# Quantised inverted-bottleneck convolution with squeeze-excite, then a two-layer Mamba block

A Trainium2 kernel in Tile, and a series of changes to it. Each change is traced through the code, then its result is given.

The first phase loops over 32 images: TensorE expands the channels, the nine depthwise taps run on TensorE or VectorE by channel tile, and the gated projection plus residual is stored to `x1d`. The second phase walks 256 units (128 chunks of 784 columns, two layers); `prepare` normalises and projects a unit, `decay`, `inject` and `scan` run 24 steps per unit, and `finish` projects the result to the second layer's `seq1` or to `pred`. Each step of `prepare` and `finish` carries a time, and the dictionaries `todo` and `early` turn those times into program order under `tc.manual_schedule()`. Tile adds the semaphore waits and hands out slots by tag, while deltas, inputs and B/C rows pass through DRAM tiles to be broadcast across partitions. The last phase turns the collected `stats` into a batch norm and adds the result to `x1d`.

## The inputs

The reference program's inputs, by name, type and shape:

~~~text
x: float32 [32, 96, 56, 56]
L0_conv_w1: float32 [576, 96, 1, 1]
L0_conv_g1: float32 [576]
L0_conv_b1: float32 [576]
L0_conv_m1: float32 [576]
L0_conv_v1: float32 [576]
L0_conv_w2: float32 [576, 1, 3, 3]
L0_conv_g2: float32 [576]
L0_conv_b2: float32 [576]
L0_conv_m2: float32 [576]
L0_conv_v2: float32 [576]
L0_conv_se_w1: float32 [24, 576, 1, 1]
L0_conv_se_b1: float32 [24]
L0_conv_se_w2: float32 [576, 24, 1, 1]
L0_conv_se_b2: float32 [576]
L0_conv_w3: float32 [96, 576, 1, 1]
L0_conv_g3: float32 [96]
L0_conv_b3: float32 [96]
L0_conv_m3: float32 [96]
L0_conv_v3: float32 [96]
L1_conv_ln_g: float32 [2, 96]
L1_conv_ln_b: float32 [2, 96]
L1_conv_in_w: float32 [2, 96, 384]
L1_conv_conv_w: float32 [2, 192, 4]
L1_conv_conv_b: float32 [2, 192]
L1_conv_xproj_w: float32 [2, 192, 38]
L1_conv_dt_w: float32 [2, 6, 192]
L1_conv_dt_b: float32 [2, 192]
L1_conv_A_log: float32 [2, 192, 16]
L1_conv_Dp: float32 [2, 192]
L1_conv_out_w: float32 [2, 192, 96]
L1_conv_gp_w: float32 [96, 96]
L1_conv_gp_b: float32 [96]
L1_conv_fus_w: float32 [96, 192]
L1_conv_fus_b: float32 [96]
L1_conv_bn_g: float32 [96]
L1_conv_bn_b: float32 [96]
~~~

## The kernel

This version passes the check below.

~~~python
import math
from contextlib import ExitStack
import numpy as np
import concourse.bass as bass
import concourse.tile as tile
from concourse import bass_isa, mybir
from concourse._compat import with_exitstack
from concourse.masks import make_identity
F32 = mybir.dt.float32
AF = mybir.ActivationFunctionType
ALU = mybir.AluOpType
AX = mybir.AxisListType
PSUM = bass.MemoryType.PSUM
DRAM = bass.MemoryType.DRAM
EPS = 1e-5
B, C, H, W = 32, 96, 56, 56
L = H * W
HID, RED = 576, 24
NCT = 5
CTP = [128, 128, 128, 128, 64]
NL, NS, DIN, RANK, KC = 2, 16, 192, 6, 4
LC = 784
HB = LC // 2
LP = 512
NQ = L // LC
RB = HB // W
DG = 8
DB, SN = 32, 4
SG = NS // SN
NB = DIN // 64
NT = 2 * NB * SG
TK = 112
NK = LC // TK
ROUND = 12582912.0
PE_TILES = (0, 1)
FOLD = NCT - 1
SEEN = [(ct, r) for ct in PE_TILES for r in range(4)] + [(ct, 0) for ct in range(NCT) if ct not in PE_TILES]
NSEE = len(SEEN)
G1, B1, M1, V1, G2, B2, M2, V2, SEB2, TAP = 0, 1, 2, 3, 4, 5, 6, 7, 8, 9
NHP = TAP + 9
G3, B3, M3, V3, GPB, FUSB, BNG, BNB, LNG, LNB = 0, 1, 2, 3, 4, 5, 6, 7, 8, 10
NCP = 12
@with_exitstack
def conv_mamba_kernel(ctx, tc, a, out):
    nc = tc.nc
    v, s, g, pe, sp = nc.vector, nc.scalar, nc.gpsimd, nc.tensor, nc.sync
    const = ctx.enter_context(tc.tile_pool(name="const", bufs=1))
    dram = ctx.enter_context(tc.tile_pool(name="dram", bufs=1, space=DRAM))
    def halves(ap):
        return ap.rearrange("p (a l) -> p a l", a=2)
    x1d = [dram.tile([C, L], F32, name=f"x1d{b}", tag=f"x1d{b}") for b in range(B)]
    pred = [dram.tile([C, L], F32, name=f"pred{b}", tag=f"pred{b}") for b in range(B)]
    def load(name, shape):
        t = const.tile(list(shape), F32, name=name, tag=name)
        sp.dma_start(t, a[name])
        return t
    cp = load("cp", [C, NCP])
    epsc = const.tile([128, 1], F32, name="epsc", tag="epsc")
    v.memset(epsc, EPS)
    gpw = load("gpw", [C, C])
    fusw = load("fusw", [C, 2, C])
    g2 = const.tile([C, B], F32, name="g2", tag="g2")
    stats = const.tile([C, B * NQ * 2, 6], F32, name="stats", tag="stats")
    def bn_fold(pool, gam, bet, mean, var, p, n, name):
        inv = pool.tile([p, n], F32, name=f"inv{name}", tag=f"inv{name}")
        sh = pool.tile([p, n], F32, name=f"sh{name}", tag=f"sh{name}")
        s.activation(inv, var, AF.Sqrt, bias=epsc[:p])
        v.reciprocal(inv, inv)
        v.tensor_mul(inv, inv, gam)
        v.tensor_mul(sh, mean, inv)
        v.tensor_sub(sh, bet, sh)
        return inv, sh
    with ExitStack() as ph:
        wts = ph.enter_context(tc.tile_pool(name="l0w", bufs=1))
        small = ph.enter_context(tc.tile_pool(name="l0s", bufs=2))
        xin = ph.enter_context(tc.tile_pool(name="l0x", bufs=3))
        hp3 = ph.enter_context(tc.tile_pool(name="l0hp", bufs=1))
        hid = ph.enter_context(tc.tile_pool(name="l0h", bufs=13))
        xo = ph.enter_context(tc.tile_pool(name="l0o", bufs=2))
        dps = ph.enter_context(tc.tile_pool(name="l0d", bufs=4, space=PSUM))
        mm = ph.enter_context(tc.tile_pool(name="mm", bufs=2, space=PSUM))
        def banks(name):
            return mm.tile([128, 2, 512], F32, name=name, tag="mm")
        def loadw(name, shape):
            t = wts.tile(list(shape), F32, name=name, tag=name)
            sp.dma_start(t, a[name])
            return t
        def wtile(name, shape):
            return wts.tile(list(shape), F32, name=name, tag=name)
        hp = loadw("hp", [128, NCT, NHP])
        w1 = loadw("w1", [C, HID])
        w3 = loadw("w3", [128, NCT, C])
        sew1 = loadw("sew1", [128, NCT, RED])
        sew2 = loadw("sew2", [RED, NCT, 128])
        seb1 = loadw("seb1", [RED, 1])
        def fake_quant(w, p, shape, name):
            mx = small.tile([p, 1], F32, name=f"mx{name}", tag=f"mx{name}", bufs=1)
            sc = small.tile([p, 1], F32, name=f"sc{name}", tag=f"sc{name}", bufs=1)
            rs = small.tile([p, 1], F32, name=f"rs{name}", tag=f"rs{name}", bufs=1)
            q = small.tile([p, *shape], F32, name=f"q{name}", tag=f"q{name}", bufs=1)
            axis = AX.X if len(shape) == 1 else AX.XY
            v.tensor_reduce(mx, w, axis, ALU.max, apply_absolute_value=True)
            g.partition_all_reduce(sc, mx, p, bass_isa.ReduceOp.max)
            v.tensor_scalar(sc, sc, 1.0 / 127.0, None, ALU.mult)
            v.reciprocal(rs, sc)
            v.tensor_scalar(q, w, rs, None, ALU.mult)
            v.tensor_scalar(q, q, ROUND, ROUND, ALU.add, ALU.subtract)
            v.tensor_scalar(q, q, sc, None, ALU.mult)
            v.tensor_sub(q, q, w)
            v.tensor_add(w, w, q)
        fake_quant(w1, C, [HID], "w1")
        fake_quant(hp[:, :, TAP : TAP + 9], 128, [NCT, 9], "w2")
        fake_quant(w3, 128, [NCT, C], "w3")
        inv1, sh1 = bn_fold(wts, hp[:, :, G1], hp[:, :, B1], hp[:, :, M1], hp[:, :, V1], 128, NCT, "1")
        inv2, sh2 = bn_fold(wts, hp[:, :, G2], hp[:, :, B2], hp[:, :, M2], hp[:, :, V2], 128, NCT, "2")
        inv3, sh3 = bn_fold(wts, cp[:, G3 : G3 + 1], cp[:, B3 : B3 + 1], cp[:, M3 : M3 + 1], cp[:, V3 : V3 + 1], C, 1, "3")
        def turned(name, t, shape):
            to = wtile(name, [128, NSEE, *shape])
            for e, (ct, r) in enumerate(SEEN):
                if ct == FOLD:
                    parts = [(slice(h * 64, h * 64 + 64), slice(0, 64)) for h in range(2)]
                elif r == 0:
                    parts = [(slice(0, 128), slice(0, 128))]
                else:
                    parts = [
                        (slice(q * 32, q * 32 + 32), slice((q - r) % 4 * 32, (q - r) % 4 * 32 + 32)) for q in range(4)
                    ]
                for rows, src in parts:
                    sp.dma_start(to[rows, e], t[src, ct])
            return to
        def folded(name, t):
            to = wtile(name, [128, t.shape[-1]])
            for h in range(2):
                sp.dma_start(to[h * 64 : h * 64 + 64], t[:64])
            return to
        finv = folded("finv", inv1[:, FOLD : FOLD + 1])
        fsh = folded("fsh", sh1[:, FOLD : FOLD + 1])
        ftap = folded("ftap", hp[:, FOLD, TAP : TAP + 9])
        tinv = turned("tinv", inv2.unsqueeze(2), [1])
        tsh = turned("tsh", sh2.unsqueeze(2), [1])
        tseb = turned("tseb", hp[:, :, SEB2 : SEB2 + 1], [1])
        tw3 = turned("tw3", w3, [C])
        tsew1 = turned("tsew1", sew1, [RED])
        tsew2 = wtile("tsew2", [RED, NSEE, 128])
        for e, (ct, r) in enumerate(SEEN):
            for q in range(4):
                src = q % 2 * 32 if ct == FOLD else (q - r) % 4 * 32
                v.tensor_copy(tsew2[:, e, q * 32 : q * 32 + 32], sew2[:, ct, src : src + 32])
        eye0 = wtile("eye0", [128, 128])
        make_identity(nc, eye0)
        eye32 = wtile("eye32", [128, 32])
        v.tensor_reduce(eye32, eye0.rearrange("p (g m) -> p m g", m=32), AX.X, ALU.add)
        diag = wtile("diag", [128, len(PE_TILES), 9, 32])
        for n, ct in enumerate(PE_TILES):
            for t in range(9):
                v.tensor_scalar(diag[:, n, t, :], eye32, hp[:, ct, TAP + t : TAP + t + 1], None, ALU.mult)
        NHB = 3
        hpad = []
        for i in range(NHB):
            t = hp3.tile([128, H + 2, W + 2], F32, name=f"hpad{i}", tag=f"hpad{i}")
            v.memset(t, 0.0)
            hpad.append(t)
        hfold = hp3.tile([128, H // 2 + 2, W + 2], F32, name="hfold", tag="hfold")
        v.memset(hfold, 0.0)
        xs, maps, h2s, pools, se = {}, {}, {}, {}, {}
        def load_x(b):
            if b < B:
                xs[b] = xin.tile([C, L], F32, name=f"x{b}", tag="x")
                sp.dma_start(xs[b], a["x"][b])
        def expand(b, ct, qs):
            if not 0 <= b < B:
                return
            p = CTP[ct]
            if qs[0] == 0:
                maps[b, ct] = hpad[len(maps) % NHB]
            hb = maps[b, ct]
            for q in qs:
                ps = banks(f"c1_{b}_{ct}_{q}")
                for k in range(2):
                    c0 = q * LC + k * HB
                    pe.matmul(ps[:p, k, :HB], w1[:, ct * 128 : ct * 128 + p], xs[b][:, c0 : c0 + HB], start=True, stop=True)
                r0 = 1 + q * 2 * RB
                s.activation(
                    hb[:p, r0 : r0 + 2 * RB, 1 : W + 1].rearrange("p (a r) w -> p a r w", a=2),
                    ps[:p, :, :HB].rearrange("p a (r w) -> p a r w", w=W),
                    AF.Silu, bias=sh1[:p, ct : ct + 1], scale=inv1[:p, ct : ct + 1],
                )
        def expand_fold(b):
            if not 0 <= b < B:
                return
            w = w1[:, FOLD * 128 : FOLD * 128 + 64]
            for m in range(2):
                ps = banks(f"cf_{b}_{m}")
                for k in range(2):
                    for h in range(2):
                        c0 = h * 2 * LC + m * LC + k * HB
                        pe.matmul(ps[h * 64 : h * 64 + 64, k, :HB], w, xs[b][:, c0 : c0 + HB], start=True, stop=True)
                r0 = 1 + m * 2 * RB
                s.activation(
                    hfold[:, r0 : r0 + 2 * RB, 1 : W + 1].rearrange("p (a r) w -> p a r w", a=2),
                    ps[:, :, :HB].rearrange("p a (r w) -> p a r w", w=W), AF.Silu, bias=fsh, scale=finv,
                )
            ps = banks(f"ch_{b}")
            for h in range(2):
                r, row = slice(h * 64, h * 64 + 64), H // 2 - h
                pe.matmul(ps[r, 0, :W], w, xs[b][:, row * W : row * W + W], start=True, stop=True)
            for h in range(2):
                r = slice(h * 64, h * 64 + 64)
                s.activation(hfold[r, 0 if h else H // 2 + 1, 1 : W + 1], ps[r, 0, :W], AF.Silu, bias=fsh[r], scale=finv[r])
        def h2(b, ct, half):
            t = h2s[b, ct, half] = hid.tile([128, 4, HB], F32, name=f"h2_{b}_{ct}_{half}", tag="h2")
            return t
        def pooled(b, ct, r, half):
            if b not in pools:
                pools[b] = small.tile([128, 2, NSEE], F32, name=f"pool{b}", tag="pool", bufs=3)
            return pools[b][:, half, SEEN.index((ct, r)) : SEEN.index((ct, r)) + 1]
        def taps_pe(b, ct, half):
            if not 0 <= b < B:
                return
            n, hb = PE_TILES.index(ct), maps[b, ct]
            ps = [dps.tile([128, 512], F32, name=f"dw_{b}_{ct}_{half}_{r}", tag="dw") for r in range(4)]
            for t in range(9):
                dy, dx = divmod(t, 3)
                for r in range(4):
                    r0 = half * (H // 2) + r * RB + dy
                    for gr in range(4):
                        src, to = slice(gr * 32, gr * 32 + 32), (gr + r) % 4 * 32
                        pe.matmul(
                            ps[r][to : to + 32, :HB], diag[src, n, t, :], hb[src, r0 : r0 + RB, dx : dx + W],
                            start=t == 0, stop=t == 8, skip_group_check=True,
                        )
            to = h2(b, ct, half)
            for r in range(4):
                e = SEEN.index((ct, r))
                s.activation(
                    to[:, r, :], ps[r][:, :HB], AF.Silu, bias=tsh[:, e], scale=tinv[:, e], accum_out=pooled(b, ct, r, half)
                )
        def taps_dve(b, ct, half, ts):
            if not 0 <= b < B:
                return
            p, hb = CTP[ct], maps[b, ct]
            if ts[0] == 0:
                h2(b, ct, half)
            acc = h2s[b, ct, half][:p].rearrange("p r (y w) -> p (r y) w", w=W)
            for t in ts:
                dy, dx = divmod(t, 3)
                r0 = half * (H // 2) + dy
                src = hb[:p, r0 : r0 + H // 2, dx : dx + W]
                tap = hp[:p, ct, TAP + t : TAP + t + 1]
                if t == 0:
                    v.tensor_scalar(acc, src, tap, None, ALU.mult)
                else:
                    v.scalar_tensor_tensor(acc, src, tap, acc, ALU.mult, ALU.add)
        def taps_fold(b, ts):
            if not 0 <= b < B:
                return
            if ts[0] == 0:
                h2(b, FOLD, 0)
            acc = h2s[b, FOLD, 0].rearrange("p r (y w) -> p (r y) w", w=W)
            for t in ts:
                dy, dx = divmod(t, 3)
                src, tap = hfold[:, dy : dy + H // 2, dx : dx + W], ftap[:, t : t + 1]
                if t == 0:
                    v.tensor_scalar(acc, src, tap, None, ALU.mult)
                else:
                    v.scalar_tensor_tensor(acc, src, tap, acc, ALU.mult, ALU.add)
        def silu_dve(b, ct, half):
            if not 0 <= b < B:
                return
            e = SEEN.index((ct, 0))
            t = h2s[b, ct, half]
            s.activation(t, t, AF.Silu, bias=tsh[:, e], scale=tinv[:, e], accum_out=pooled(b, ct, 0, half))
        def squeeze(b):
            if not 0 <= b < B:
                return
            d = se[b] = {}
            hsum = d["hsum"] = small.tile([128, NSEE], F32, name=f"hsum{b}", tag="hsum")
            pool = pools.pop(b)
            v.tensor_add(hsum[:, : NSEE - 1], pool[:, 0, : NSEE - 1], pool[:, 1, : NSEE - 1])
            v.tensor_copy(hsum[:, NSEE - 1 :], pool[:, 0, NSEE - 1 :])
        def excite1(b):
            if not 0 <= b < B:
                return
            d = se[b]
            p1 = banks(f"se1_{b}")
            for e in range(NSEE):
                pe.matmul(p1[:RED, 0, 0:1], tsew1[:, e, :], d["hsum"][:, e : e + 1], start=e == 0, stop=e == NSEE - 1)
            s1 = d["s1"] = small.tile([RED, 1], F32, name=f"s1_{b}", tag="s1")
            s.activation(s1, p1[:RED, 0, 0:1], AF.Silu, bias=seb1, scale=1.0 / L)
        def excite2(b):
            if not 0 <= b < B:
                return
            d = se[b]
            p2 = banks(f"se2_{b}")
            for e in range(NSEE):
                pe.matmul(p2[:, 0, e : e + 1], tsew2[:, e, :], d["s1"], start=True, stop=True)
            gate = d["gate"] = small.tile([128, NSEE], F32, name=f"gate{b}", tag="gate")
            v.tensor_add(gate, tseb.rearrange("p e o -> p (e o)"), p2[:, 0, :NSEE])
            s.activation(gate, gate, AF.Sigmoid)
        def gated_w3(b):
            if not 0 <= b < B:
                return
            w3s = se[b]["w3s"] = small.tile([128, NSEE, C], F32, name=f"w3s{b}", tag="w3s", bufs=1)
            v.tensor_mul(w3s, tw3, se[b]["gate"].unsqueeze(2).to_broadcast([128, NSEE, C]))
            se[b]["xsum"] = small.tile([C, NQ], F32, name=f"xsum{b}", tag="xsum")
        def project(b, half):
            if not 0 <= b < B:
                return
            w3s = se[b]["w3s"]
            for q in (2 * half, 2 * half + 1):
                ps = banks(f"c3_{b}_{q}")
                for k in range(2):
                    r = 2 * (q - 2 * half) + k
                    for ct in range(NCT):
                        e = SEEN.index((ct, r if ct in PE_TILES else 0))
                        p = slice(half * 64, half * 64 + 64) if ct == FOLD else slice(0, 128)
                        h = h2s[b, ct, 0 if ct == FOLD else half]
                        pe.matmul(ps[:C, k, :HB], w3s[p, e, :], h[p, r, :], start=ct == 0, stop=ct == NCT - 1)
                x1 = se[b]["x1", q] = xo.tile([C, LC], F32, name=f"x1_{b}_{q}", tag="x1")
                s.activation(halves(x1), ps[:C, :, :HB], AF.Identity, bias=sh3, scale=inv3)
                g.tensor_add(x1, x1, xs[b][:, q * LC : (q + 1) * LC])
                sp.dma_start(x1d[b][:, q * LC : (q + 1) * LC], x1)
        def sum_x(b, half):
            if not 0 <= b < B:
                return
            for q in (2 * half, 2 * half + 1):
                v.tensor_reduce(se[b]["xsum"][:, q : q + 1], se[b].pop(("x1", q)), AX.X, ALU.add)
            if half == 1:
                xm = se[b]["xm"] = small.tile([C, 1], F32, name=f"xmean{b}", tag="xmean")
                v.tensor_reduce(xm, se[b]["xsum"], AX.X, ALU.add)
        def global_branch(b):
            if not 0 <= b < B:
                return
            d = se.pop(b)
            p3 = banks(f"gp_{b}")
            pe.matmul(p3[:C, 0, 0:1], gpw, d["xm"], start=True, stop=True)
            gp = small.tile([C, 1], F32, name=f"gp{b}", tag="gp")
            s.activation(gp, p3[:C, 0, 0:1], AF.Relu, bias=cp[:, GPB : GPB + 1], scale=1.0 / L)
            pe.matmul(p3[:C, 1, 0:1], fusw[:, 1, :], gp, start=True, stop=True)
            s.activation(g2[:, b : b + 1], p3[:C, 1, 0:1], AF.Identity, bias=cp[:, FUSB : FUSB + 1])
            xs.pop(b)
        P0, P1 = PE_TILES
        D0, D1 = (ct for ct in range(NCT) if ct not in PE_TILES and ct != FOLD)
        load_x(0)
        load_x(1)
        with tc.manual_schedule():
            expand(0, D0, range(4))
            expand(0, P0, range(4))
            for b in range(B + 1):
                silu_dve(b - 1, FOLD, 0)
                taps_dve(b, D0, 0, range(3))
                taps_pe(b, P0, 0)
                squeeze(b - 1)
                taps_dve(b, D0, 0, range(3, 5))
                excite1(b - 1)
                taps_pe(b, P0, 1)
                excite2(b - 1)
                taps_dve(b, D0, 0, range(5, 9))
                expand(b, D1, range(4))
                gated_w3(b - 1)
                silu_dve(b, D0, 0)
                taps_dve(b, D0, 1, range(7))
                project(b - 1, 0)
                taps_dve(b, D0, 1, range(7, 9))
                sum_x(b - 1, 0)
                taps_dve(b, D1, 0, range(6))
                silu_dve(b, D0, 1)
                project(b - 1, 1)
                load_x(b + 2)
                expand(b, P1, range(4))
                taps_dve(b, D1, 0, range(6, 9))
                sum_x(b - 1, 1)
                taps_dve(b, D1, 1, range(9))
                silu_dve(b, D1, 0)
                taps_pe(b, P1, 0)
                expand_fold(b)
                global_branch(b - 1)
                taps_pe(b, P1, 1)
                taps_fold(b, range(9))
                silu_dve(b, D1, 1)
                expand(b + 1, D0, range(4))
                expand(b + 1, P0, range(4))
    with ExitStack() as ph:
        wts = ph.enter_context(tc.tile_pool(name="l1w", bufs=1))
        dpool = ph.enter_context(tc.tile_pool(name="l1da", bufs=2, space=PSUM))
        cpool = ph.enter_context(tc.tile_pool(name="l1c", bufs=1, space=PSUM))
        ypool = ph.enter_context(tc.tile_pool(name="l1y", bufs=1, space=PSUM))
        pp = ph.enter_context(tc.tile_pool(name="l1p", bufs=2, space=PSUM))
        udram = ph.enter_context(tc.tile_pool(name="l1u", bufs=3, space=DRAM))
        init = ExitStack()
        once = init.enter_context(tc.tile_pool(name="l1i", bufs=1))
        def loadw(name, shape, pool=wts):
            t = pool.tile(list(shape), F32, name=name, tag=name)
            sp.dma_start(t, a[name])
            return t
        def bank(name):
            return pp.tile([128, 512], F32, name=name, tag="p")
        def wt(shape, tag, bufs, n):
            return work.tile(shape, F32, name=f"{tag}_{n}", tag=tag, bufs=bufs)
        cen = loadw("cen", [C, C])
        mean1 = loadw("mean1", [C, 1])
        inw = loadw("inw", [C, NL, 2 * DIN], once)
        oww = loadw("outw", [C, NL, 2, C], once)
        dpc = loadw("dp", [C, NL, 2, KC + 3], once)
        eye = wts.tile([128, 128], F32, name="eye", tag="eye")
        make_identity(nc, eye)
        rel = wts.tile([128, DB], F32, name="rel", tag="rel")
        v.tensor_reduce(rel, eye.rearrange("p (m s) -> p m s", s=SN), AX.X, ALU.add)
        def pieces():
            for m in range(DIN // DB):
                hc, c0 = divmod(m * DB, C)
                for h in range(2):
                    r0 = h * 64 + m % 2 * DB
                    yield slice(r0, r0 + DB), m // 2, h, slice(c0, c0 + DB), hc
        outw = wts.tile([128, NL, NB, C], F32, name="outw", tag="outwb")
        dp = wts.tile([128, NL, NB, 2], F32, name="dp", tag="dpb")
        for to, k, h, src, hc in pieces():
            sp.dma_start(outw[to, :, k, :], a["outw"][src, :, hc, :])
            sp.dma_start(dp[to, :, k, :], a["dp"][src, :, hc, KC + 1 : KC + 3])
        araw = loadw("acol", [128, NL, NT], once)
        move = once.tile([128, SG, DG, SN], F32, name="move", tag="move")
        v.tensor_copy(move, eye.rearrange("p (j s d) -> p j d s", j=SG, s=SN))
        acol = wts.tile([128, SG, NL, 2 * NB], F32, name="acol", tag="acolb")
        ps = bank("acol")
        for j in range(SG):
            for m in range(DB // DG):
                pe.matmul(
                    ps[m * 32 : m * 32 + 32, j * NL * 2 * NB : (j + 1) * NL * 2 * NB], move[:, j].rearrange("p d s -> p (d s)"),
                    araw[:, :, m :: DB // DG], start=True, stop=True,
                )
        s.activation(acol, ps[:, : SG * NL * 2 * NB].rearrange("p (j i t) -> p j i t", j=SG, i=NL), AF.Exp)
        v.tensor_scalar(acol, acol, -1.0, None, ALU.mult)
        wz = wts.tile([C + 1, NL, DIN], F32, name="wz", tag="wz")
        wx = wts.tile([C + 1, NL, KC, DIN], F32, name="wx", tag="wx")
        lnb = once.tile([C, NL, C + 1], F32, name="lnb", tag="lnb")
        v.memset(lnb, 0.0)
        inx = once.tile([C + 1, NL, DIN], F32, name="inx", tag="inx")
        for i in range(NL):
            v.tensor_copy(lnb[:, i, C : C + 1], cp[:, LNB + i : LNB + i + 1])
            ps = bank(f"lnb_{i}")
            pe.matmul(ps[: C + 1, : 2 * DIN], lnb[:, i, :], inw[:, i, :], start=True, stop=True)
            v.tensor_copy(inx[C : C + 1, i, :], ps[C : C + 1, :DIN])
            v.tensor_copy(wz[C : C + 1, i, :], ps[C : C + 1, DIN : 2 * DIN])
            gain = cp[:, LNG + i : LNG + i + 1]
            v.tensor_scalar(inx[:C, i, :], inw[:, i, :DIN], gain, None, ALU.mult)
            v.tensor_scalar(wz[:C, i, :], inw[:, i, DIN:], gain, None, ALU.mult)
            for h in range(2):
                cols = slice(h * C, h * C + C)
                ps = bank(f"cw_{i}_{h}")
                for o in range(KC + 1):
                    to = ps[: C + 1, o * C : o * C + C]
                    pe.matmul(to, dpc[:, i, h, o : o + 1].to_broadcast([C, C + 1]), eye[:C, :C], start=True, stop=True)
                v.tensor_mul(
                    wx[:, i, :, cols], ps[: C + 1, : KC * C].rearrange("p (o m) -> p o m", o=KC),
                    inx[:, i, cols].unsqueeze(1).to_broadcast([C + 1, KC, C]),
                )
                last_tap = wx[C : C + 1, i, KC - 1, cols]
                v.tensor_add(last_tap, last_tap, ps[C : C + 1, KC * C : KC * C + C])
        wbc = wts.tile([128, NL, NB, 64], F32, name="wbc", tag="wbc")
        g.memset(wbc, 0.0)
        wd = wts.tile([128, NL, NB, 64], F32, name="wd", tag="wd")
        g.memset(wd, 0.0)
        dd = wts.tile([128, NL, NB, 64], F32, name="dd", tag="dd")
        for to, k, h, src, hc in pieces():
            sp.dma_start(wbc[to, :, k, : 2 * NS], a["xpw"][src, :, hc, RANK:])
            sp.dma_start(wbc[to, :, k, 2 * NS : 2 * NS + RANK], a["xpw"][src, :, hc, :RANK])
        for h in range(2):
            for i in range(NL):
                to = wd[h * 64 + 2 * NS : h * 64 + 2 * NS + RANK, i, :, :]
                sp.dma_start(to, a["dtw"][:, i, :].rearrange("r (k m) -> r k m", k=NB))
        outt = once.tile([C, DIN], F32, name="outt", tag="outt")
        for h in range(2):
            ps = bank(f"outt_{h}")
            pe.matmul(ps[:C, :C], oww[:, NL - 1, h, :], eye[:C, :C], start=True, stop=True)
            v.tensor_copy(outt[:, h * C : h * C + C], ps[:C, :C])
        for i in range(NL):
            for k in range(NB):
                for h in range(2):
                    r = slice(h * 64, h * 64 + 64)
                    v.tensor_scalar(dd[r, i, k, :], eye[r, r], dp[r, i, k, 1:2], None, ALU.mult)
        for k in range(NB):
            ps = bank(f"wf_{k}")
            for h in range(2):
                r = slice(h * 64, h * 64 + 64)
                pe.matmul(ps[r, :C], outt[:, k * 64 : k * 64 + 64], fusw[:, 0, :], start=True, stop=True)
            v.tensor_copy(outw[:, NL - 1, k, :], ps[:, :C])
        state = [wts.tile([128, NT], F32, name=f"state{i}", tag=f"state{i}") for i in range(NL)]
        xn = wts.tile([C + 1, KC - 1 + LC], F32, name="xn", tag="xn")
        g.memset(xn[C : C + 1, :], 1.0)
        tails = [wts.tile([C + 1, KC - 1], F32, name=f"tail{i}", tag=f"tail{i}") for i in range(NL)]
        init.close()
        work = ph.enter_context(tc.tile_pool(name="l1", bufs=1))
        MAIN = "natural_log_exp_and_others"
        nch = B * NQ
        units = [(0, 0), (1, 0)]
        for c in range(2, nch):
            units += [(c, 0), (c - 2, 1)]
        units += [(nch - 2, 1), (nch - 1, 1)]
        data = [{} for _ in units]
        seqs = {}
        def through(t, func):
            s.activation(t, t, func)
            s.preload_act_table_set(MAIN)
        both = [slice(h * 64, h * 64 + 64) for h in range(2)]
        def cols(h):
            return slice(h * HB, h * HB + HB)
        def prepare(n):
            c, i = units[n]
            b, q = divmod(c, NQ)
            d = data[n]
            def load():
                if i == 0:
                    seqs[c, 0] = wt([C, LC], "seq0", 3, n)
                    sp.dma_start(seqs[c, 0], x1d[b][:, q * LC : (q + 1) * LC])
            def center(h):
                ps = d["cen", h] = bank(f"cen_{n}_{h}")
                pe.matmul(ps[:C, :HB], cen, seqs[c, i][:, cols(h)], start=True, stop=True)
            def square(h):
                if h == 0:
                    d["xm"] = wt([C, LC], "xm", 1, n)
                    d["sq"] = wt([C, LC], "sq", 1, n)
                s.copy(d["xm"][:, cols(h)], d["cen", h][:C, :HB])
                s.activation(d["sq"][:, cols(h)], d["cen", h][:C, :HB], AF.Square)
            def variance():
                ps = d["var"] = bank(f"var_{n}")
                for k in range(NK):
                    pe.matmul(ps[:TK, k : k + 1], d["sq"][:, k * TK : (k + 1) * TK], mean1, start=True, stop=True)
            def root():
                va = d["va"] = wt([TK, NK], "va", 1, n)
                rs = d["rs"] = d["var"][:TK, 16 : 16 + NK]
                s.activation(va, d["var"][:TK, :NK], AF.Identity, bias=epsc[:TK])
                s.activation(rs, va, AF.Ln)
                s.activation(rs, rs, AF.Exp, scale=-0.5)
                if q > 0:
                    s.copy(xn[:, : KC - 1], tails[i])
            def newton(step):
                va, rs = d["va"], d["rs"]
                if step == 0:
                    d["nw"] = wt([TK, NK], "nw", 1, n)
                    v.scalar_tensor_tensor(d["nw"], rs, -0.5, va, ALU.mult, ALU.mult)
                if step == 1:
                    v.tensor_mul(d["nw"], d["nw"], rs)
                if step == 2:
                    to = wt([TK, NK], "rs", 1, n)
                    v.scalar_tensor_tensor(to, d["nw"], 1.5, rs, ALU.add, ALU.mult)
                    d["rs"] = to
                    if q == 0:
                        g.memset(xn[:, : KC - 1], 0.0)
            def spread_root(h):
                ps = d["rstd", h] = bank(f"rstd_{n}_{h}")
                for k in range(NK):
                    lo, hi = max(k * TK, h * HB), min((k + 1) * TK, h * HB + HB)
                    if lo < hi:
                        pe.matmul(
                            ps[:C, lo - h * HB : hi - h * HB], d["rs"][:, k : k + 1].to_broadcast([TK, C]),
                            eye[:TK, lo - k * TK : hi - k * TK], start=True, stop=True,
                        )
            def normalise(h):
                to = xn[:C, KC - 1 + h * HB : KC - 1 + h * HB + HB]
                v.tensor_mul(to, d["xm"][:, cols(h)], d["rstd", h][:C, :HB])
            def trail():
                if q + 1 < NQ:
                    s.copy(tails[i], xn[:, LC:])
            def conv(k, taps):
                if taps[0] == 0:
                    d["xs", k] = bank(f"xs_{n}_{k}")
                for o in taps:
                    for h in range(2):
                        pe.matmul(
                            d["xs", k][h * 64 : h * 64 + 64, :HB], wx[:, i, o, k * 64 : k * 64 + 64],
                            xn[:, o + h * HB : o + h * HB + HB], start=o == 0, stop=o == KC - 1,
                        )
            def keep(tag, bufs, ps, k):
                if k == 0:
                    d[tag] = wt([128, NB, HB], tag, bufs, n)
                if tag == "dl":
                    s.activation(d[tag][:, k, :], d[ps, k][:, :HB], AF.Identity, bias=dp[:, i, k, 0:1])
                else:
                    s.copy(d[tag][:, k, :], d[ps, k][:, :HB])
            def gate(k):
                ps = d["zp", k] = bank(f"z_{n}_{k}")
                for h in range(2):
                    pe.matmul(
                        ps[h * 64 : h * 64 + 64, :HB], wz[:, i, k * 64 : k * 64 + 64],
                        xn[:, KC - 1 + h * HB : KC - 1 + h * HB + HB], start=True, stop=True,
                    )
            def project_bc():
                ps = d["bcp"] = bank(f"bc_{n}")
                for k in range(NB):
                    for r in both:
                        pe.matmul(ps[r, :HB], wbc[r, i, k], d["xc"][r, k, :], start=k == 0, stop=k == NB - 1)
            def store_bc():
                bc = d["bcs"] = wt([128, HB], "bcs", 1, n)
                s.copy(bc, d["bcp"][:, :HB])
                d["bc"] = udram.tile([2 * NS, LC], F32, name=f"bcd_{n}", tag="bcd")
                for h in range(2):
                    sp.dma_start(d["bc"][:, cols(h)], bc[h * 64 : h * 64 + 2 * NS, :])
            def project_dt(k):
                ps = d["dtp", k] = bank(f"dt_{n}_{k}")
                for r in both:
                    pe.matmul(ps[r, :HB], wd[r, i, k, :], d["bcs"][r, :], start=True, stop=True)
            def spread(tag, t):
                to = d[tag] = udram.tile([DIN, LC], F32, name=f"{tag}d_{n}", tag=f"{tag}d")
                for h in range(2):
                    sp.dma_start(to[:, cols(h)].rearrange("(k m) l -> m k l", k=NB), t[h * 64 : h * 64 + 64])
            def softplus():
                through(d["dl"], AF.Softplus)
                spread("delta", d["dl"])
            def input_u():
                d["us"] = wt([128, NB, HB], "us", 1, n)
                g.tensor_mul(d["us"][:, 1:], d["dl"][:, 1:], d["xc"][:, 1:])
            def bring_x():
                d["up"] = bank(f"up_{n}")
                s.copy(d["up"][:, :HB], d["xc"][:, 0])
            def input_u0():
                v.tensor_mul(d["us"][:, 0], d["dl"][:, 0], d["up"][:, :HB])
                spread("u", d["us"])
            late, then = (9, 4) if n in (3, len(units) - 1) else (0, 0)
            steps = [(-4, load)]
            for h in range(2):
                steps += [(-1 + h + late, lambda h=h: center(h)), (-1 + 1 + h + late, lambda h=h: square(h))]
            steps += [(-1 + 2 + late, variance), (-1 + 3 + late, root), *[(t + late, lambda m=m: newton(m)) for m, t in enumerate((2, 2, 3))]]
            for h in range(2):
                steps += [(8 + h + then, lambda h=h: spread_root(h)), (11 + then, lambda h=h: normalise(h))]
            steps += [(11 + 3 + then, trail)]
            for k in range(NB):
                t = (12, 14, 16)[k] + then
                steps += [(t, lambda k=k: conv(k, (0, 1))), (t + 1, lambda k=k: conv(k, (2, 3)))]
                steps += [((14, 16, 18)[k] + then, lambda k=k: keep("xc", 3, "xs", k))]
            steps += [(18.5 + then, lambda: through(d["xc"], AF.Silu)), (20 + then, project_bc), (21 + then, store_bc)]
            for k in range(NB):
                steps += [((17, 19, 21)[k] + then, lambda k=k: gate(k)), ((18, 20, 22)[k] + then, lambda k=k: keep("z", 3, "zp", k))]
                steps += [((22, 22, 23)[k] + then, lambda k=k: project_dt(k)), ((23, 23, 24)[k] + then, lambda k=k: keep("dl", 1, "dtp", k))]
            steps += [(26.5 + then, lambda: through(d["z"], AF.Silu)), (34.5 + then, softplus), (35 + then, input_u)]
            steps += [(36 + then, bring_x), (36 + then, input_u0)]
            return steps
        def finish(n):
            c, i = units[n]
            b, q = divmod(c, NQ)
            d = data[n]
            def project(k):
                if k is None:
                    old = seqs.pop((c, i))
                    through = eye[:C, :C] if i + 1 < NL else fusw[:, 0, :]
                    for h in range(2):
                        d["o", h] = bank(f"o_{n}_{h}")
                        pe.matmul(d["o", h][:C, :HB], through, old[:, cols(h)], start=True, stop=False)
                    return
                for h in range(2):
                    r = slice(h * 64, h * 64 + 64)
                    pe.matmul(d["o", h][:C, :HB], outw[r, i, k, :], d["z"][r, k, :], start=False, stop=k == NB - 1)
            def store(h):
                if i + 1 < NL:
                    if h == 0:
                        seqs[c, i + 1] = wt([C, LC], f"seq{i + 1}", 3, n)
                    s.copy(seqs[c, i + 1][:, cols(h)], d["o", h][:C, :HB])
                    return
                if h == 0:
                    d["pre"] = wt([C, LC], "sq", 1, n)
                s.activation(d["pre"][:, cols(h)], d["o", h][:C, :HB], AF.Identity, bias=g2[:, b : b + 1])
            def count():
                if i + 1 == NL:
                    for h in range(2):
                        v.bn_stats(stats[:, 2 * c + h, :], d["pre"][:, cols(h)])
                    sp.dma_start(pred[b][:, q * LC : (q + 1) * LC], d["pre"])
                data[n] = {}
            return [
                (4, lambda: [project(k) for k in (None, 0, 1)]), (5, lambda: project(2)),
                (6, lambda: store(0)), (7, lambda: store(1)), (19, count),
            ]
        LAG = 5
        def place(t):
            k, r = divmod(t, 2 * SG)
            return k, r // 2, r % 2
        def fetch(at, tags):
            n, t = divmod(at, NT)
            if not 0 <= n < len(units):
                return
            k, j, p = place(t)
            d = data[n]
            for tag in tags:
                if tag in ("delta", "u"):
                    if j == 0:
                        if p == 0:
                            d[tag, k] = wt([128, 2, LC], f"{tag}b", 2, f"{n}_{t}")
                        to = d[tag, k][:, p, :]
                        c0 = DB * (2 * k + p)
                        sp.dma_start(to, d[tag][c0 : c0 + DB, :].unsqueeze(1).to_broadcast([DB, SN, LC]))
                elif k == 0 and p == 0:
                    to = d[tag, j] = wt([128, LC], tag, 4 if tag == "B" else 5, f"{n}_{t}")
                    c0 = "BC".index(tag) * NS + j * SN
                    sp.dma_start(to, d["bc"][c0 : c0 + SN, :].unsqueeze(0).to_broadcast([DB, SN, LC]))
        das, bxs, hhs, hcs, cps, yps = {}, {}, {}, {}, {}, {}
        def decay(at):
            n, t = divmod(at, NT)
            i, d = units[n][1], data[n]
            k, j, p = place(t)
            das[at] = dpool.tile([128, 2 * 512], F32, name=f"da_{at}", tag="da")
            s.activation(das[at][:, :LC], d["delta", k][:, p, :], AF.Exp, scale=acol[:, j, i, 2 * k + p : 2 * k + p + 1])
        def bring(at):
            n, t = divmod(at, NT)
            k, j, p = place(t)
            if p == 1:
                cps[at] = cpool.tile([128, LP], F32, name=f"cp_{at}", tag="cp")
                s.copy(cps[at], data[n]["C", j][:, :LP])
        def beside(x):
            return x.unsqueeze(1).to_broadcast([128, 2, x.shape[-1]])
        def inject(at):
            n, t = divmod(at, NT)
            k, j, p = place(t)
            if p == 0:
                bx = wt([128, 2, LC], "bx", 3, at)
                g.tensor_mul(bx, data[n]["u", k], beside(data[n]["B", j]))
                for p in range(2):
                    bxs[at + p] = bx[:, p, :]
        def scan(at):
            n, t = divmod(at, NT)
            (c, i), d = units[n], data[n]
            k, j, p = place(t)
            if p == 0:
                hhs[at] = wt([128, 2, LC], "hh", 3, at)
                hcs[at] = wt([128, 2, LC], "hc", 4, at)
            v.tensor_tensor_scan(
                hhs[at - p][:, p, :], das.pop(at)[:, :LC], bxs.pop(at), state[i][:, t : t + 1] if c % NQ else 0.0,
                ALU.mult, ALU.add,
            )
        def product(at):
            if place(at % NT)[2] == 1:
                v.tensor_mul(hcs[at - 1][:, :, :LP], hhs[at - 1][:, :, :LP], beside(cps.pop(at)))
        def rest(at):
            n, t = divmod(at, NT)
            k, j, p = place(t)
            if p == 1:
                g.tensor_mul(hcs[at - 1][:, :, LP:], hhs[at - 1][:, :, LP:], beside(data[n]["C", j][:, LP:]))
        def save(at):
            n, t = divmod(at, NT)
            c, i = units[n]
            p = place(t)[2]
            hh = hhs[at - p] if p == 0 else hhs.pop(at - p)
            if c % NQ + 1 < NQ:
                s.copy(state[i][:, t : t + 1], hh[:, p, LC - 1 :])
        def reduce(at):
            n, t = divmod(at, NT)
            i, d = units[n][1], data[n]
            k, j, p = place(t)
            if p == 0:
                return
            if j == 0:
                yps[k] = ypool.tile([128, 512], F32, name=f"y_{n}_{k}", tag="y")
                for r in both:
                    pe.matmul(yps[k][r, :HB], dd[r, i, k, :], d["xc"][r, k, :], start=True, stop=False, skip_group_check=True)
            hc = hcs.pop(at - 1)
            for h in range(2):
                for p in range(2):
                    r0 = h * 64 + p * DB
                    pe.matmul(
                        yps[k][r0 : r0 + DB, :HB], rel, hc[:, p, h * HB : h * HB + HB],
                        start=False, stop=j == SG - 1, skip_group_check=True,
                    )
        def gated(at):
            n, t = divmod(at, NT)
            k, j, p = place(t)
            if j == SG - 1 and p == 1:
                d = data[n]
                v.tensor_mul(d["z"][:, k, :], d["z"][:, k, :], yps.pop(k)[:, :HB])
        total = len(units) * NT
        todo, early = {}, {}
        for n in reversed(range(len(units))):
            for t, step in prepare(n):
                (todo if t % 1 == 0 else early).setdefault((n - 2) * NT + math.ceil(t), []).append(step)
            for t, step in finish(n):
                todo.setdefault((n + 1) * NT + t, []).append(step)
        s.preload_act_table_set(MAIN)
        with tc.manual_schedule():
            for at in range(min(todo), total + NT):
                if 0 <= at + 4 < total:
                    inject(at + 4)
                if 0 <= at + 1 < total:
                    decay(at + 1)
                if 0 <= at < total:
                    bring(at)
                for step in early.get(at, ()):
                    step()
                if 0 <= at - LAG - 1 < total:
                    gated(at - LAG - 1)
                if 0 <= at < total:
                    scan(at)
                if 0 <= at - 1 < total:
                    product(at - 1)
                if 0 <= at - 2 < total:
                    save(at - 2)
                if 0 <= at < total:
                    rest(at)
                if 0 <= at - LAG < total:
                    reduce(at - LAG)
                for step in todo.get(at, ()):
                    step()
                fetch(at + 8, ("delta", "u", "C"))
                fetch(at + 9, ("B",))
    with ExitStack() as ph:
        last = ph.enter_context(tc.tile_pool(name="last", bufs=3))
        one = ph.enter_context(tc.tile_pool(name="last1", bufs=1))
        mv = one.tile([C, 2], F32, name="mv", tag="mv")
        v.bn_aggr(mv, stats.rearrange("p n k -> p (n k)"))
        inv, sh = bn_fold(one, cp[:, BNG : BNG + 1], cp[:, BNB : BNB + 1], mv[:, 0:1], mv[:, 1:2], C, 1, "bn")
        for b in range(B):
            pre = last.tile([C, L], F32, name=f"lp{b}", tag="lp")
            res = last.tile([C, L], F32, name=f"lr{b}", tag="lr")
            sp.dma_start(pre, pred[b])
            sp.dma_start(res, x1d[b])
            s.activation(pre, pre, AF.Identity, bias=sh, scale=inv)
            v.tensor_add(res, res, pre)
            sp.dma_start(out[b], res)
def _layout(inp):
    f = {k: np.asarray(x) for k, x in inp.items()}
    l0 = {k[len("L0_conv_"):]: x for k, x in f.items() if k.startswith("L0_conv_")}
    l1 = {k[len("L1_conv_"):]: x for k, x in f.items() if k.startswith("L1_conv_")}
    def tiles(x):
        x = x.reshape(HID, -1)
        x = np.concatenate([x, np.zeros((NCT * 128 - HID, x.shape[1]), x.dtype)])
        return x.reshape(NCT, 128, -1).transpose(1, 0, 2)
    hidden = ["g1", "b1", "m1", "v1", "g2", "b2", "m2", "v2", "se_b2", "w2"]
    chans = [l0[k] for k in ("g3", "b3", "m3", "v3")] + [l1[k] for k in ("gp_b", "fus_b", "bn_g", "bn_b")]
    din = np.concatenate([l1["conv_w"]] + [l1[k][:, :, None] for k in ("conv_b", "dt_b", "Dp")], axis=2)
    at = np.arange(128)
    sel = np.zeros((C, NT // 2, 128), np.float32)
    for j in range(NT // 2):
        sel[DG * j + at % DG, j, at] = 1.0
    arrays = {
        "x": f["x"].reshape(B, C, L),
        "hp": np.concatenate([tiles(l0[k]) for k in hidden], axis=2),
        "w1": l0["w1"].reshape(HID, C).T,
        "w3": tiles(l0["w3"].reshape(C, HID).T),
        "sew1": tiles(l0["se_w1"].reshape(RED, HID).T),
        "sew2": tiles(l0["se_w2"]).transpose(2, 1, 0),
        "seb1": l0["se_b1"][:, None],
        "cp": np.concatenate([np.stack(chans, axis=1), l1["ln_g"].T, l1["ln_b"].T], axis=1),
        "gpw": l1["gp_w"].T,
        "fusw": l1["fus_w"].reshape(C, 2, C).transpose(2, 1, 0),
        "inw": l1["in_w"].transpose(1, 0, 2),
        "xpw": l1["xproj_w"].reshape(NL, 2, C, -1).transpose(2, 0, 1, 3),
        "dtw": l1["dt_w"].transpose(1, 0, 2),
        "outw": l1["out_w"].reshape(NL, 2, C, C).transpose(2, 0, 1, 3),
        "dp": din.reshape(NL, 2, C, -1).transpose(2, 0, 1, 3),
        "acol": l1["A_log"].reshape(NL, NT, DG, NS).transpose(3, 2, 0, 1).reshape(128, NL, NT),
        "cen": np.eye(C, dtype=np.float32) - np.float32(1.0 / C),
        "mean1": np.full((C, 1), 1.0 / C, np.float32),
        "eyek": np.eye(TK, dtype=np.float32),
        "sel": sel,
        "rel": sel.transpose(2, 1, 0),
    }
    return {k: np.ascontiguousarray(x) for k, x in arrays.items()}
def kernel(**inputs):
    import concourse.bacc as _bacc
    from concourse.bass_utils import run_bass_kernel_spmd as _run
    nc = _bacc.Bacc("TRN2", target_bir_lowering=False, num_devices=1)
    arrays, aps = {}, {}
    for name, x in _layout(inputs).items():
        arrays[f"in_{name}_dram"] = x
        aps[name] = nc.dram_tensor(f"in_{name}_dram", x.shape, mybir.dt.from_np(x.dtype), kind="ExternalInput").ap()
    out = nc.dram_tensor("out_0_dram", (B, C, L), F32, kind="ExternalOutput").ap()
    with tile.TileContext(nc) as tc:
        conv_mamba_kernel(tc, aps, out)
    r = _run(nc, [arrays], core_ids=[0])
    return r.results[0]["out_0_dram"].reshape(B, C, H, W)
~~~

## The check

Each version is built for the chip and then run in the instruction-level simulator with its race detector on. The run must end, and the outputs must be finite and agree with the reference within bounds. A version can fail by a data race (a PSUM bank conflict among them), a semaphore race, a deadlock, NaN or inf, wrong values, a read of memory that it has not written, or a refusal by the build. The simulator fills memory that was never written with NaN and refuses most reads of bytes that still belong to an earlier tile. Tile gives a tile its slot at its first write; tiles of one tag take their slots in the order in which the code first writes them, while other ready work may be reordered; a deadlock over slots is found when the kernel is built.

## Change 1, to the kernel above

~~~diff
--- before.py
+++ after.py
@@ -527,7 +527,7 @@
                     pe.matmul(ps[:TK, k : k + 1], d["sq"][:, k * TK : (k + 1) * TK], mean1, start=True, stop=True)
             def root():
                 va = d["va"] = wt([TK, NK], "va", 1, n)
-                rs = d["rs"] = d["var"][:TK, 16 : 16 + NK]
+                rs = d["rs"] = wt([TK, NK], "rs", 1, n)
                 s.activation(va, d["var"][:TK, :NK], AF.Identity, bias=epsc[:TK])
                 s.activation(rs, va, AF.Ln)
                 s.activation(rs, rs, AF.Exp, scale=-0.5)
~~~

The inverse root that `root` computes moves from spare columns of the `var` PSUM bank to an SBUF tile of tag `rs`, which has one buffer. Two things are to be checked: whether the last step of `newton` can obtain a slot for `to` while it still reads `rs`, and whether `spread_root` reads the refined root before the next unit's `root` overwrites that slot.

`root` takes `rs` from `wt([TK, NK], "rs", 1, n)`, and its `Ln` activation is the first write, so the only slot of the tag goes to that tile. All three steps of `newton` read it. `spread_root` does not, because step 2 has set `d["rs"] = to` before. The last reader is therefore `v.scalar_tensor_tensor(to, d["nw"], 1.5, rs, ALU.add, ALU.mult)`.

That same instruction is the first write of `to = wt([TK, NK], "rs", 1, n)`, which asks for the same tag. Two tiles must be live at once and there is 1 slot. The instruction cannot start until `rs` gives up the slot, and `rs` cannot give it up until the instruction has read it. The circle closes on one instruction, already in unit 0.

`NT` is 24, so the next unit's `root` comes at offset 26 or later, after `spread_root` at 8 and 9, or at 12 and 13 where `then` is 4. That order is valid, but the slots deadlock before it matters.

Verdict: it deadlocks.

Result: the version deadlocked.

~~~text
DeadlockException: Deadlock detected!
Tile rs_0_28183 (needed by I-28184, InstTensorScalarPtr from kernel.py::545) is waiting for a slot of tag 'rs' of pool 'l1' (bufs=1); all of that tag's slots are held by rs_0_28176.
If the tiles on a line above must be live at the same time, raise bufs= for their tag or give some of them another tag.
  line 862, in kernel: with tile.TileContext(nc) as tc:
~~~

## Change 2, to the kernel above

~~~diff
--- before.py
+++ after.py
@@ -527,25 +527,21 @@
                     pe.matmul(ps[:TK, k : k + 1], d["sq"][:, k * TK : (k + 1) * TK], mean1, start=True, stop=True)
             def root():
                 va = d["va"] = wt([TK, NK], "va", 1, n)
-                rs = d["rs"] = d["var"][:TK, 16 : 16 + NK]
+                rs = d["rs"] = wt([TK, NK], "rs", 1, n)
                 s.activation(va, d["var"][:TK, :NK], AF.Identity, bias=epsc[:TK])
                 s.activation(rs, va, AF.Ln)
                 s.activation(rs, rs, AF.Exp, scale=-0.5)
                 if q > 0:
                     s.copy(xn[:, : KC - 1], tails[i])
-            def newton(step):
+            def newton():
                 va, rs = d["va"], d["rs"]
-                if step == 0:
-                    d["nw"] = wt([TK, NK], "nw", 1, n)
-                    v.scalar_tensor_tensor(d["nw"], rs, -0.5, va, ALU.mult, ALU.mult)
-                if step == 1:
-                    v.tensor_mul(d["nw"], d["nw"], rs)
-                if step == 2:
-                    to = wt([TK, NK], "rs", 1, n)
-                    v.scalar_tensor_tensor(to, d["nw"], 1.5, rs, ALU.add, ALU.mult)
-                    d["rs"] = to
-                    if q == 0:
-                        g.memset(xn[:, : KC - 1], 0.0)
+                nw = wt([TK, NK], "nw", 1, n)
+                g.tensor_mul(nw, rs, rs)
+                g.tensor_mul(nw, nw, va)
+                g.tensor_scalar(nw, nw, -0.5, 1.5, ALU.mult, ALU.add)
+                g.tensor_mul(rs, rs, nw)
+                if q == 0:
+                    g.memset(xn[:, : KC - 1], 0.0)
             def spread_root(h):
                 ps = d["rstd", h] = bank(f"rstd_{n}_{h}")
                 for k in range(NK):
@@ -607,22 +603,17 @@
                 through(d["dl"], AF.Softplus)
                 spread("delta", d["dl"])
             def input_u():
-                d["us"] = wt([128, NB, HB], "us", 1, n)
-                g.tensor_mul(d["us"][:, 1:], d["dl"][:, 1:], d["xc"][:, 1:])
-            def bring_x():
-                d["up"] = bank(f"up_{n}")
-                s.copy(d["up"][:, :HB], d["xc"][:, 0])
-            def input_u0():
-                v.tensor_mul(d["us"][:, 0], d["dl"][:, 0], d["up"][:, :HB])
-                spread("u", d["us"])
+                u = wt([128, NB, HB], "us", 1, n)
+                g.tensor_mul(u, d["dl"], d["xc"])
+                spread("u", u)
             late, then = (9, 4) if n in (3, len(units) - 1) else (0, 0)
             steps = [(-4, load)]
             for h in range(2):
-                steps += [(-1 + h + late, lambda h=h: center(h)), (-1 + 1 + h + late, lambda h=h: square(h))]
-            steps += [(-1 + 2 + late, variance), (-1 + 3 + late, root), *[(t + late, lambda m=m: newton(m)) for m, t in enumerate((2, 2, 3))]]
+                steps += [(-1 + h + late, lambda h=h: center(h)), (h + late, lambda h=h: square(h))]
+            steps += [(1 + late, variance), (2 + late, root), (3 + late, newton)]
             for h in range(2):
                 steps += [(8 + h + then, lambda h=h: spread_root(h)), (11 + then, lambda h=h: normalise(h))]
-            steps += [(11 + 3 + then, trail)]
+            steps += [(14 + then, trail)]
             for k in range(NB):
                 t = (12, 14, 16)[k] + then
                 steps += [(t, lambda k=k: conv(k, (0, 1))), (t + 1, lambda k=k: conv(k, (2, 3)))]
@@ -632,7 +623,6 @@
                 steps += [((17, 19, 21)[k] + then, lambda k=k: gate(k)), ((18, 20, 22)[k] + then, lambda k=k: keep("z", 3, "zp", k))]
                 steps += [((22, 22, 23)[k] + then, lambda k=k: project_dt(k)), ((23, 23, 24)[k] + then, lambda k=k: keep("dl", 1, "dtp", k))]
             steps += [(26.5 + then, lambda: through(d["z"], AF.Silu)), (34.5 + then, softplus), (35 + then, input_u)]
-            steps += [(36 + then, bring_x), (36 + then, input_u0)]
             return steps
         def finish(n):
             c, i = units[n]
@@ -795,8 +785,8 @@
                     reduce(at - LAG)
                 for step in todo.get(at, ()):
                     step()
-                fetch(at + 8, ("delta", "u", "C"))
-                fetch(at + 9, ("B",))
+                fetch(at + 8, ("delta", "C"))
+                fetch(at + 9, ("u", "B"))
     with ExitStack() as ph:
         last = ph.enter_context(tc.tile_pool(name="last", bufs=3))
         one = ph.enter_context(tc.tile_pool(name="last1", bufs=1))
~~~

The Newton step and the whole product for `us` move to GpSimd, with `rs` in SBUF and refined in place, and `u` is fetched one step earlier. Two things are to be checked: whether every operand of `newton` and `input_u` lies in SBUF and is complete when read, and whether `spread` has issued the writes of `u` before `fetch(at + 9, ...)` reads it, also where `then` is 4.

`va`, `rs` and `nw` come from `wt`, so they lie in SBUF. The one PSUM read, `d["var"][:TK, :NK]`, stays on ScalarE in `root`. GpSimd has no PSUM access (the Trainium skill, "PSUM — Partial Sum Buffer"), and none of its new operands needs any. `root` stands at 2 + `late`, `newton` at 3 + `late`, and `spread_root` at 8 + `then`; with 9 and 4 the latter two meet at 12, where `newton` is listed first. Refining in place needs one `rs` slot. `input_u` at 35 follows `softplus`, whose 34.5 puts it in `early` at 35, ahead of `todo`; `xc` had its `Silu` at 19.

`spread("u", u)` is issued at 24n − 13 + `then`, and `fetch(at + 9, ("u", "B"))` first reaches unit n at 24n − 9. With `then` 4 both fall in one iteration, and the `todo` loop stands above the fetch, so the read waits for the writes. The third `ub` tile is fetched at 24n + 7, after `inject` last reads the first at 24n + 2.

Verdict: it passes the check.

Result: the version passed the check.

## Change 3, to the kernel above

~~~diff
--- before.py
+++ after.py
@@ -48,7 +48,7 @@
     dram = ctx.enter_context(tc.tile_pool(name="dram", bufs=1, space=DRAM))
     def halves(ap):
         return ap.rearrange("p (a l) -> p a l", a=2)
-    x1d = [dram.tile([C, L], F32, name=f"x1d{b}", tag=f"x1d{b}") for b in range(B)]
+    x1d = [out[b] for b in range(B)]
     pred = [dram.tile([C, L], F32, name=f"pred{b}", tag=f"pred{b}") for b in range(B)]
     def load(name, shape):
         t = const.tile(list(shape), F32, name=name, tag=name)
@@ -798,19 +798,16 @@
                 fetch(at + 8, ("delta", "u", "C"))
                 fetch(at + 9, ("B",))
     with ExitStack() as ph:
-        last = ph.enter_context(tc.tile_pool(name="last", bufs=3))
+        last = ph.enter_context(tc.tile_pool(name="last", bufs=6))
         one = ph.enter_context(tc.tile_pool(name="last1", bufs=1))
         mv = one.tile([C, 2], F32, name="mv", tag="mv")
         v.bn_aggr(mv, stats.rearrange("p n k -> p (n k)"))
         inv, sh = bn_fold(one, cp[:, BNG : BNG + 1], cp[:, BNB : BNB + 1], mv[:, 0:1], mv[:, 1:2], C, 1, "bn")
         for b in range(B):
             pre = last.tile([C, L], F32, name=f"lp{b}", tag="lp")
-            res = last.tile([C, L], F32, name=f"lr{b}", tag="lr")
             sp.dma_start(pre, pred[b])
-            sp.dma_start(res, x1d[b])
             s.activation(pre, pre, AF.Identity, bias=sh, scale=inv)
-            v.tensor_add(res, res, pre)
-            sp.dma_start(out[b], res)
+            g.dma_start(out[b], pre, accum_op=ALU.add)
 def _layout(inp):
     f = {k: np.asarray(x) for k, x in inp.items()}
     l0 = {k[len("L0_conv_"):]: x for k, x in f.items() if k.startswith("L0_conv_")}
~~~

The first phase's result is kept in `out` instead of separate `x1d` tiles, and the last phase adds `pre` to it with an accumulating DMA. Two things are to be checked: whether the stores of `x1`, the loads of `seq0` and the accumulation stay ordered on `out[b]`, and whether an accumulating DMA with rows of `L` elements is within what the DMA engine accepts.

`x1d` is now `[out[b] for b in range(B)]`. `project` stores columns `q * LC : (q + 1) * LC` of it, and the second phase's `load` reads exactly that slice later in the code, a read-after-write for which Tile adds the wait. The accumulation's source `pre` is scaled by `inv` and `sh`, which come from `stats`. Those are filled from all 128 chunks, each derived from its own `seq0` load. Every load has therefore finished before any accumulation starts, and the first place holds.

`g.dma_start(out[b], pre, accum_op=ALU.add)` is issued from GpSimd, the queue that accumulating DMAs require. Both sides are `[C, L]` with contiguous rows, and one descriptor moves one contiguous run of the last dimension. `L` is 56 · 56 = 3136 fp32 elements. The Trainium skill, "DMA: Bandwidth & Descriptors", gives the inline add unit at most 2048 elements on trn2. Nothing in the call splits a row, so each of the 96 rows exceeds the limit by 1088 elements and the build refuses this line.

Verdict: the build refuses it.

Result: the version was refused by the build.

~~~text
AssertionError: dma_start(accum_op=add): each DMA descriptor would accumulate 3136 source elements, over the DGE compute engine's limit of 2048 (NEURON_ISA_TPB_DMA_MAX_CCE_ELEMENT); on TRN2 such a descriptor aborts, hangs or returns wrong sums. Pass max_dma_last_dim=8192 (bytes) or smaller to split the rows.
  line 860, in kernel: conv_mamba_kernel(tc, aps, out)
  line 810, in conv_mamba_kernel: g.dma_start(out[b], pre, accum_op=ALU.add)
~~~

## Change 4, to the kernel above

~~~diff
--- before.py
+++ after.py
@@ -798,19 +798,16 @@
                 fetch(at + 8, ("delta", "u", "C"))
                 fetch(at + 9, ("B",))
     with ExitStack() as ph:
-        last = ph.enter_context(tc.tile_pool(name="last", bufs=3))
+        last = ph.enter_context(tc.tile_pool(name="last", bufs=6))
         one = ph.enter_context(tc.tile_pool(name="last1", bufs=1))
         mv = one.tile([C, 2], F32, name="mv", tag="mv")
         v.bn_aggr(mv, stats.rearrange("p n k -> p (n k)"))
         inv, sh = bn_fold(one, cp[:, BNG : BNG + 1], cp[:, BNB : BNB + 1], mv[:, 0:1], mv[:, 1:2], C, 1, "bn")
         for b in range(B):
             pre = last.tile([C, L], F32, name=f"lp{b}", tag="lp")
-            res = last.tile([C, L], F32, name=f"lr{b}", tag="lr")
             sp.dma_start(pre, pred[b])
-            sp.dma_start(res, x1d[b])
             s.activation(pre, pre, AF.Identity, bias=sh, scale=inv)
-            v.tensor_add(res, res, pre)
-            sp.dma_start(out[b], res)
+            g.dma_start(out[b], pre, accum_op=ALU.add, max_dma_last_dim=4 * L // 2)
 def _layout(inp):
     f = {k: np.asarray(x) for k, x in inp.items()}
     l0 = {k[len("L0_conv_"):]: x for k, x in f.items() if k.startswith("L0_conv_")}
~~~

The last phase no longer loads `x1d` and adds it on VectorE; an accumulating DMA adds `pre` into `out[b]`, with `max_dma_last_dim` set. Two things are to be checked: whether the pieces that `max_dma_last_dim` yields are within the accumulating DMA's element limit, and whether `out[b]` holds the values of `x1d[b]` when the accumulation reads it.

`max_dma_last_dim=4 * L // 2` is 4 · 3136 / 2 = 6272 bytes, or 1568 fp32 elements. A row of `L` elements becomes two pieces of 1568, each below the accumulate unit's 2048. The pieces do not overlap, and each `b` has its own `out[b]`, so no element is named twice. The first place holds.

`x1d` is still the list of separate tiles `dram.tile([C, L], F32, ...)`. `project` writes them and `load` reads them into `seq0`. The last phase's `sp.dma_start(res, x1d[b])` and `v.tensor_add(res, res, pre)` are gone, and no line copies `x1d[b]` into `out[b]`. The only line of `conv_mamba_kernel` that reads or writes `out` is the accumulating DMA itself.

Such a DMA reads its destination, adds, and writes back. `out` is an `ExternalOutput` that nothing has written, so the simulator's fill is NaN, and NaN plus `pre` is NaN in every element of all 32 images. A chip would add to whatever the buffer held and would still lack the `x1d` term, so its values would be wrong too.

Verdict: it produces NaN or inf.

Result: the version produced NaN or inf.

~~~text
output 0 (32, 96, 56, 56): relative error nan (under 2e-2 is asked for); farthest at (0, 0, 0, 0): nan for -2.284273147583008; 9633792 of 9633792 elements are not finite
~~~

## Change 5, on top of change 2

~~~diff
--- before.py
+++ after.py
@@ -29,6 +29,7 @@
 SG = NS // SN
 NB = DIN // 64
 NT = 2 * NB * SG
+MBC = 2 * 2 * NS
 TK = 112
 NK = LC // TK
 ROUND = 12582912.0
@@ -456,17 +457,17 @@
                 )
                 last_tap = wx[C : C + 1, i, KC - 1, cols]
                 v.tensor_add(last_tap, last_tap, ps[C : C + 1, KC * C : KC * C + C])
-        wbc = wts.tile([128, NL, NB, 64], F32, name="wbc", tag="wbc")
+        wbc = wts.tile([128, NL, NB, MBC + 2 * RANK], F32, name="wbc", tag="wbc")
         g.memset(wbc, 0.0)
-        wd = wts.tile([128, NL, NB, 64], F32, name="wd", tag="wd")
+        wd = wts.tile([MBC + 2 * RANK, NL, NB, 128], F32, name="wd", tag="wd")
         g.memset(wd, 0.0)
-        dd = wts.tile([128, NL, NB, 64], F32, name="dd", tag="dd")
+        dd = wts.tile([128, NL, NB, 128], F32, name="dd", tag="dd")
         for to, k, h, src, hc in pieces():
-            sp.dma_start(wbc[to, :, k, : 2 * NS], a["xpw"][src, :, hc, RANK:])
-            sp.dma_start(wbc[to, :, k, 2 * NS : 2 * NS + RANK], a["xpw"][src, :, hc, :RANK])
+            sp.dma_start(wbc[to, :, k, h * 2 * NS : (h + 1) * 2 * NS], a["xpw"][src, :, hc, RANK:])
+            sp.dma_start(wbc[to, :, k, MBC + h * RANK : MBC + (h + 1) * RANK], a["xpw"][src, :, hc, :RANK])
         for h in range(2):
             for i in range(NL):
-                to = wd[h * 64 + 2 * NS : h * 64 + 2 * NS + RANK, i, :, :]
+                to = wd[MBC + h * RANK : MBC + (h + 1) * RANK, i, :, h * 64 : h * 64 + 64]
                 sp.dma_start(to, a["dtw"][:, i, :].rearrange("r (k m) -> r k m", k=NB))
         outt = once.tile([C, DIN], F32, name="outt", tag="outt")
         for h in range(2):
@@ -475,9 +476,7 @@
             v.tensor_copy(outt[:, h * C : h * C + C], ps[:C, :C])
         for i in range(NL):
             for k in range(NB):
-                for h in range(2):
-                    r = slice(h * 64, h * 64 + 64)
-                    v.tensor_scalar(dd[r, i, k, :], eye[r, r], dp[r, i, k, 1:2], None, ALU.mult)
+                v.tensor_scalar(dd[:, i, k, :], eye, dp[:, i, k, 1:2], None, ALU.mult)
         for k in range(NB):
             ps = bank(f"wf_{k}")
             for h in range(2):
@@ -501,7 +500,6 @@
         def through(t, func):
             s.activation(t, t, func)
             s.preload_act_table_set(MAIN)
-        both = [slice(h * 64, h * 64 + 64) for h in range(2)]
         def cols(h):
             return slice(h * HB, h * HB + HB)
         def prepare(n):
@@ -583,18 +581,16 @@
             def project_bc():
                 ps = d["bcp"] = bank(f"bc_{n}")
                 for k in range(NB):
-                    for r in both:
-                        pe.matmul(ps[r, :HB], wbc[r, i, k], d["xc"][r, k, :], start=k == 0, stop=k == NB - 1)
+                    pe.matmul(ps[: MBC + 2 * RANK, :HB], wbc[:, i, k], d["xc"][:, k, :], start=k == 0, stop=k == NB - 1)
             def store_bc():
-                bc = d["bcs"] = wt([128, HB], "bcs", 1, n)
-                s.copy(bc, d["bcp"][:, :HB])
+                bc = d["bcs"] = wt([MBC + 2 * RANK, HB], "bcs", 1, n)
+                s.copy(bc, d["bcp"][: MBC + 2 * RANK, :HB])
                 d["bc"] = udram.tile([2 * NS, LC], F32, name=f"bcd_{n}", tag="bcd")
                 for h in range(2):
-                    sp.dma_start(d["bc"][:, cols(h)], bc[h * 64 : h * 64 + 2 * NS, :])
+                    sp.dma_start(d["bc"][:, cols(h)], bc[h * 32 : h * 32 + 32, :])
             def project_dt(k):
                 ps = d["dtp", k] = bank(f"dt_{n}_{k}")
-                for r in both:
-                    pe.matmul(ps[r, :HB], wd[r, i, k, :], d["bcs"][r, :], start=True, stop=True)
+                pe.matmul(ps[:, :HB], wd[MBC:, i, k, :], d["bcs"][MBC:, :], start=True, stop=True)
             def spread(tag, t):
                 to = d[tag] = udram.tile([DIN, LC], F32, name=f"{tag}d_{n}", tag=f"{tag}d")
                 for h in range(2):
@@ -737,8 +733,7 @@
                 return
             if j == 0:
                 yps[k] = ypool.tile([128, 512], F32, name=f"y_{n}_{k}", tag="y")
-                for r in both:
-                    pe.matmul(yps[k][r, :HB], dd[r, i, k, :], d["xc"][r, k, :], start=True, stop=False, skip_group_check=True)
+                pe.matmul(yps[k][:, :HB], dd[:, i, k, :], d["xc"][:, k, :], start=True, stop=False, skip_group_check=True)
             hc = hcs.pop(at - 1)
             for h in range(2):
                 for p in range(2):
@@ -752,7 +747,9 @@
             k, j, p = place(t)
             if j == SG - 1 and p == 1:
                 d = data[n]
-                v.tensor_mul(d["z"][:, k, :], d["z"][:, k, :], yps.pop(k)[:, :HB])
+                if k == 0:
+                    d["y"] = wt([128, NB, HB], "y", 1, n)
+                v.tensor_mul(d["y"][:, k, :], d["z"][:, k, :], yps.pop(k)[:, :HB])
         total = len(units) * NT
         todo, early = {}, {}
         for n in reversed(range(len(units))):
@@ -765,9 +762,8 @@
             for at in range(min(todo), total + NT):
                 if 0 <= at + 4 < total:
                     inject(at + 4)
-                if 0 <= at + 1 < total:
-                    decay(at + 1)
                 if 0 <= at < total:
+                    decay(at)
                     bring(at)
                 for step in early.get(at, ()):
                     step()
@@ -785,7 +781,7 @@
                     reduce(at - LAG)
                 for step in todo.get(at, ()):
                     step()
-                fetch(at + 8, ("delta", "C"))
+                fetch(at + 7, ("delta", "C"))
                 fetch(at + 9, ("u", "B"))
     with ExitStack() as ph:
         last = ph.enter_context(tc.tile_pool(name="last", bufs=3))
~~~

The paired half-partition matmuls with `wbc`, `wd` and `dd` become single wider ones, `gated` writes a new tile `y`, and `decay` and the `delta` and `C` fetches run one step later. Two things are to be checked: whether rows `MBC:` of `bcs` and `wd` match and keep the halves apart in `project_dt`, and whether `project` in `finish` reads the gated product.

`MBC` is 64. `wbc` puts the dt rows of half h at columns 64 + 6h, so `bcs[MBC:]` has 12 rows, six per half. `wd[MBC:]` has the same 12, each nonzero only in its half's 64 columns after `g.memset(wd, 0.0)`. The first place holds.

`gated` writes `d["y"]`, but `project` in `finish` still multiplies `outw[r, i, k, :]` by `d["z"][r, k, :]`. The scan's product is never read, which makes values wrong in a run.

The build stops earlier, over space. Pool `l1` needs 25,184 bytes per partition for `seq0`, `seq1`, `xm`, `sq` and the small tiles, 28,224 for `xc` and `z`, 15,680 for `dl`, `us`, `y` and `bcs`, 53,312 for `deltab`, `ub`, `B` and `C`, and 62,720 for `bx`, `hh` and `hc`: 185,120 in all. `const` holds 7,520 and `l1w` 22,688, with `wbc`, `wd` and `dd` widened. Of about 208 KiB usable (the Trainium skill, "SBUF — State Buffer"), about 182,784 bytes remain. `l1` does not fit.

Verdict: the build refuses it.

Result: the version was refused by the build.

~~~text
ValueError: Not enough space for pool "l1" with 180.78125 kb per partition, max_allocated=0 in MemoryType.SB. There was 178.34375 kb per partition left
  Pool allocated at kernel.py:491
  line 849, in kernel: conv_mamba_kernel(tc, aps, out)
~~~
